# A change to a kernel

A Trainium2 kernel in Tile for eight cores. Each change is traced through the code before it is run; then its result is given, and at the end why.

## The inputs

From the reference program:

~~~python
kernel_name = 'mk_prb_d1_jaxref_r4_402321'
~~~

The reference program's inputs, by name, type and shape, before any split over the cores:

~~~text
L0_attn_x: bfloat16 [2, 4096, 256]
L0_attn_W_el: bfloat16 [256, 24]
L0_attn_b_el: bfloat16 [24]
L0_attn_W_le: bfloat16 [24, 256]
L0_attn_b_le: bfloat16 [256]
L0_ffn_w1: bfloat16 [256, 1024]
L0_ffn_b1: bfloat16 [1024]
L0_ffn_w2: bfloat16 [1024, 256]
L0_ffn_b2: bfloat16 [256]
~~~

## The kernel

This version passes the check below.

~~~python
import math
import ml_dtypes
import numpy as np
import concourse.bass as bass
import concourse.tile as tile
from concourse import mybir
from concourse.libnrt import (
    PhysicalAddress,
    get_dma_mask_from_physical,
    logical_to_physical_core_id,
)
N_CORES = 8
D_MODEL = 256
D_HID = 1024
N_TOK = 8192
TOK = N_TOK // N_CORES
P = 128
NT = TOK // P
NQ = 4
TQ = NT // NQ
NG = NT // 4
QTOK = TQ * P
NB = 24
HB = D_HID // P
CW = D_MODEL + NB
N_WARM = 10
PE = mybir.EngineType.PE
ACT = mybir.EngineType.Activation
DVE = mybir.EngineType.DVE
BF = mybir.dt.bfloat16
F32 = mybir.dt.float32
ALU = mybir.AluOpType
ACTF = mybir.ActivationFunctionType
AX = mybir.AxisListType
POOL = mybir.EngineType.Pool
SP = mybir.EngineType.SP
GOLAY_A = np.array(
    [
        [1, 1, 1, 0, 1, 1, 1, 0, 0, 0, 1, 1],
        [1, 1, 0, 1, 1, 1, 0, 0, 0, 1, 1, 0],
        [1, 0, 1, 1, 1, 0, 0, 0, 1, 1, 0, 1],
        [0, 1, 1, 1, 0, 0, 0, 1, 1, 0, 1, 1],
        [0, 0, 0, 0, 1, 1, 1, 1, 1, 1, 1, 1],
        [1, 1, 1, 1, 0, 0, 0, 0, 0, 0, 0, 0],
        [0, 0, 0, 0, 1, 1, 1, 1, 0, 0, 0, 0],
        [1, 1, 0, 0, 1, 1, 0, 0, 1, 1, 0, 0],
        [1, 0, 1, 0, 1, 0, 1, 0, 1, 0, 1, 0],
        [0, 1, 0, 1, 0, 1, 0, 1, 0, 1, 0, 1],
        [1, 0, 0, 1, 1, 0, 0, 1, 1, 0, 0, 1],
        [0, 1, 1, 0, 0, 1, 1, 0, 0, 1, 1, 0],
    ],
    dtype=np.float32,
)
def input_shard_spec():
    return {}
def _bf16_consts():
    n = np.arange(D_MODEL)
    ang = 2.0 * np.pi * np.outer(n, n) / D_MODEL
    hart = (np.cos(ang) + np.sin(ang)) / 16.0
    hart = hart.reshape(2, P, D_MODEL).transpose(1, 0, 2)
    return np.ascontiguousarray(hart).astype(ml_dtypes.bfloat16)
def _small_consts():
    hmat = np.concatenate([GOLAY_A.T, np.eye(12, dtype=np.float32)], axis=1)
    chk = np.zeros((P, 48), np.float32)
    for t in range(4):
        chk[32 * t : 32 * t + NB, 12 * t : 12 * t + 12] = hmat.T
    packed = np.ascontiguousarray(np.concatenate([np.eye(P), chk], axis=1).astype(ml_dtypes.bfloat16))
    packed = packed.view(np.float32)
    p = np.arange(P)
    e = p[:, None] * 8 + np.arange(8)[None, :]
    sc = np.array([2.0, 4.0, 8.0, 16.0, 32.0])
    inside = e[:, None, :] < (sc * sc)[None, :, None]
    limit = np.where(inside, 0.0, -3.0e38)
    lx = np.log(sc)
    den = 5.0 * np.sum(lx * lx) - np.sum(lx) ** 2
    coef = -(5.0 * lx - np.sum(lx)) / den
    val = e + 1.0
    table = coef[None, :, None] * np.log(val)[:, None, :]
    k = np.stack([p, p + P], axis=1)
    ka = np.abs(np.where(k < 128, k, k - 256)) / 256.0 + 1e-08
    base = np.concatenate([np.pi - ka, np.pi / 2 + ka], axis=1)
    slope = np.concatenate([-1.0 - 0.5 * ka, -1.0 - 0.1 * ka * ka], axis=1)
    quad = np.full((P, 4), -0.2)
    parts = [limit.reshape(P, 40), val, table.reshape(P, 40), base, slope, quad]
    return np.concatenate([packed] + [a.astype(np.float32) for a in parts], axis=1)
def kernel(tc: tile.TileContext, ins: dict, outs: list) -> None:
    nc = tc.nc
    out = outs[0]
    x = ins["L0_attn_x"][:, :, :].rearrange("b s d -> (b s) d")
    hart_d = nc.inline_tensor(_bf16_consts(), name="hart_c")
    cf_np = _small_consts()
    cf_d = nc.inline_tensor(cf_np, name="cf")
    CF = cf_np.shape[1]
    with (
        tc.sbuf_pool(name="sb", bufs=1) as sb,
        tc.psum_pool(name="ps_t", bufs=1) as ps_t,
        tc.psum_pool(name="ps_h", bufs=4) as ps_h,
        tc.psum_pool(name="ps_o", bufs=2) as ps_o,
        tc.psum_pool(name="ps_m", bufs=1) as ps_m,
    ):
        xs = sb.tile([P, 8], BF, name="xs")
        cf = sb.tile([P, CF], F32, name="cf_s")
        xt = [sb.tile([P, n, D_MODEL], BF, name=f"x{i}") for i, n in enumerate((1, 1, TQ, NT - 2 * TQ))]
        def xtile(t):
            return xt[t][:, 0, :] if t < 2 else xt[2][:, t - 2, :] if t < 4 else xt[3][:, t - 4, :]
        def xtiles(a, b):
            return xt[2][:, a - 2 : b - 2, :] if a < 4 else xt[3][:, a - 4 : b - 4, :]
        w1 = [sb.tile([P, 2, D_HID // 2], BF, name=f"w1{i}") for i in range(2)]
        w2 = sb.tile([P, HB, D_MODEL], BF, name="w2")
        hx = sb.tile([P, 2, D_MODEL], BF, name="hx")
        wel = sb.tile([P, 2, NB], BF, name="wel")
        b1r = sb.tile([HB, P], BF, name="b1r")
        belb = sb.tile([P, NB], BF, name="belb")
        w4b = sb.tile([P, D_MODEL], BF, name="w4b")
        w4 = sb.tile([P, D_MODEL], BF, name="w4")
        w1v = ins["L0_ffn_w1"][:, :].rearrange("(c p) h -> p c h", p=P)
        nc.scalar.dma_start(out=xs[:], in_=x[0:4, :].rearrange("r (p e) -> (r p) e", e=8))
        hh = D_HID // 2
        for arm in tc.SwitchCoreId([SP], n=256):
            rank = arm.logical % N_CORES
            xm = x[rank * TOK : (rank + 1) * TOK, :].rearrange("(p t) d -> p t d", t=NT)
            for t in range(TQ):
                nc.sync.dma_start(out=xt[t][:], in_=xm[:, t : t + 1, :])
            nc.sync.dma_start(out=cf[:], in_=cf_d[:, :])
            nc.sync.dma_start(out=xt[2][:], in_=xm[:, TQ : 2 * TQ, :])
            nc.sync.dma_start(out=w1[0][:], in_=w1v[:, :, 0:hh])
            nc.sync.dma_start(out=w1[1][:], in_=w1v[:, :, hh:])
            nc.sync.dma_start(out=xt[3][:], in_=xm[:, 2 * TQ :, :])
        nc.sync.dma_start(out=hx[:], in_=hart_d[:, :, :])
        nc.sync.dma_start(out=w2[:], in_=ins["L0_ffn_w2"][:, :].rearrange("(c p) d -> p c d", p=P))
        nc.sync.dma_start(
            out=belb[:], in_=ins["L0_attn_b_el"][:].rearrange("(o n) -> o n", o=1).broadcast_to([P, NB])
        )
        warm = sb.tile([P, 256], BF, name="warm")
        nc.vector.memset(warm[:], 0.0)
        rowavg = sb.tile([P, P], BF, name="rowavg")
        nc.vector.memset(rowavg[:], 0.0)
        blkavg = sb.tile([P, 4], BF, name="blkavg")
        nc.vector.memset(blkavg[:], 0.0)
        for r in range(4):
            nc.vector.memset(rowavg[32 * r : 32 * r + 32, 32 * r : 32 * r + 32], 1.0 / D_MODEL)
        for b, n in enumerate((1, 2, 8, 32)):
            nc.vector.memset(blkavg[0:n, b : b + 1], 0.25 ** (b + 1))
        ones_b = sb.tile([P, P], BF, name="ones_b")
        nc.vector.memset(ones_b[:], 1.0)
        ones = sb.tile([P, P], F32, name="ones")
        nc.vector.memset(ones[:], 1.0)
        neg_half = sb.tile([P, 4], F32, name="neg_half")
        nc.vector.memset(neg_half[:], -0.5)
        eps = sb.tile([P, 1], F32, name="eps")
        nc.vector.memset(eps[:], 1e-05)
        junk = sb.tile([P, 3], F32, name="junk")
        nc.vector.memset(w4[:], 0.0)
        nc.vector.memset(w4b[:], 0.0)
        bits = [sb.tile([P, 4, 32], BF, name=f"bits{g}") for g in range(NG)]
        for g in range(NG):
            nc.vector.memset(bits[g][:], 1.0)
        nc.gpsimd.dma_start(out=b1r[:], in_=ins["L0_ffn_b1"][:].rearrange("(c p) -> c p", p=P))
        nc.gpsimd.dma_start(out=wel[:], in_=ins["L0_attn_W_el"][:, :].rearrange("(c p) n -> p c n", p=P))
        for t in range(4):
            nc.sync.dma_start(out=w4[32 * t : 32 * t + NB, :], in_=ins["L0_attn_W_le"][:, :])
        for i, b in enumerate(("L0_attn_b_le", "L0_ffn_b2")):
            nc.sync.dma_start(
                out=w4[NB + i : P : 32, :], in_=ins[b][:].rearrange("(o d) -> o d", o=1).broadcast_to([4, D_MODEL])
            )
        o = 0
        def cut(n):
            nonlocal o
            o += n
            return cf[:, o - n : o]
        packed = cut(P // 2 + 24).bitcast(BF)
        ident, chk = packed[:, 0:P], packed[:, P : P + 48]
        limit = cut(40).rearrange("p (b e) -> p b e", b=5)
        val = cut(8)
        table = cut(40)
        base, slope, quad = cut(4), cut(4), cut(4)
        pw = ps_o.tile([P, 512], F32, name="po")
        def warm_up(n):
            for _ in range(n):
                nc.tensor.matmul(pw[:, 0:256], lhsT=warm[:, 0:P], rhs=warm[:], start=True, stop=True)
        xnT = [sb.tile([P, 2, n * P], BF, name=f"xnT{q}") for q, n in enumerate((TQ, TQ, 2 * TQ))]
        mv = [sb.tile([P, 2], F32, name=f"mv{t}") for t in range(2)] + [None] * (NT - 2)
        rstd = [sb.tile([P, 1], F32, name=f"rstd{t}") for t in range(2)] + [None] * (NT - 2)
        mv4 = sb.tile([P, 4, 2], F32, name="mv4")
        rstd4 = sb.tile([P, 4], F32, name="rstd4")
        xn = [sb.tile([P, D_MODEL], BF, name=f"xn{t}") for t in range(NT)]
        mv2 = sb.tile([P, 2, 2], F32, name="mv2b")
        rstd2 = sb.tile([P, 2], F32, name="rstd2b")
        for t in range(2, NT):
            m, r, o = (mv2, rstd2, t - 2) if t < 4 else (mv4, rstd4, t - 4)
            mv[t], rstd[t] = m[:, o, :], r[:, o : o + 1]
        bst = [sb.tile([P, 6], F32, name=f"bst{t}") for t in range(NT)]
        def stats(t):
            nc.vector.bn_stats(out=bst[t][:], in_=xtile(t))
        def aggr(t):
            nc.vector.bn_aggr(out=mv[t][:], in_=bst[t][:])
        def root_act(t):
            nc.scalar.activation(
                out=rstd[t][:], in_=mv[t][:, 1:2], func=ACTF.Abs_reciprocal_sqrt, bias=eps[:], scale=1.0
            )
        def root_pool(r, v, n):
            nc.gpsimd.tensor_scalar(out=r, in0=v, scalar1=1e-05, scalar2=None, op0=ALU.add)
            nc.gpsimd.tensor_tensor(out=r, in0=r, in1=neg_half[:, 0:n], op=ALU.pow)
        def root_eps(t):
            nc.vector.tensor_scalar(out=rstd[t], in0=mv[t][:, 1:2], scalar1=1e-05, scalar2=None, op0=ALU.add)
            nc.gpsimd.tensor_tensor(out=rstd[t], in0=rstd[t], in1=neg_half[:, 0:1], op=ALU.pow)
        def norm(t):
            nc.vector.tensor_scalar(
                out=xn[t][:],
                in0=xtile(t),
                scalar1=mv[t][:, 0:1],
                scalar2=rstd[t][:],
                op0=ALU.subtract,
                op1=ALU.mult,
            )
        def new_pt():
            pt = ps_t.tile([P, 1024], BF, name="pt")
            return pt, pt[:, 0 : 2 * QTOK].rearrange("p (c t) -> p c t", c=2)
        def turn(t, ptv):
            tt = t % TQ
            for c in range(2):
                nc.tensor.transpose(ptv[:, c, tt * P : (tt + 1) * P], xn[t][:, c * P : (c + 1) * P], ident)
        pm = ps_m.tile([P, 512], F32, name="pm")
        mean = sb.tile([P, 5], F32, name="mean")
        xl = sb.tile([P, 5, 8], F32, name="xl")
        above = sb.tile([P, 5, 8], BF, name="above")
        hit = sb.tile([P, 5, 8], F32, name="hit")
        hsum = sb.tile([P, 1], F32, name="hsum")
        dd = sb.tile([P, 1], F32, name="dd")
        arg = sb.tile([P, 4], F32, name="arg")
        sn = sb.tile([P, 4], F32, name="sn")
        g = sb.tile([P, 2], F32, name="g")
        def dim_sums():
            pv = pm[:, 0:40].rearrange("p (b e) -> p b e", b=5)
            for b in range(5):
                lhsT = rowavg[:] if b == 4 else blkavg[:, b : b + 1].broadcast_to([P, P])
                n = 4 if b == 0 else 8
                nc.tensor.matmul(pv[:, b, 0:n], lhsT=lhsT, rhs=xs[:, 0:n], start=True, stop=True)
        def dim_means():
            pv = pm[:, 0:40].rearrange("p (b e) -> p b e", b=5)
            nc.vector.tensor_reduce(out=mean[:, 0:1], in_=pv[:, 0, 0:4], axis=AX.X, op=ALU.add)
            nc.vector.tensor_reduce(out=mean[:, 1:5], in_=pv[:, 1:5, :], axis=AX.X, op=ALU.add)
        def dim_mask():
            nc.gpsimd.tensor_tensor(out=xl[:], in0=xs[:].unsqueeze(1).broadcast_to([P, 5, 8]), in1=limit, op=ALU.add)
        def dim_above():
            nc.vector.tensor_tensor(
                out=above[:], in0=xl[:], in1=mean[:].unsqueeze(2).broadcast_to([P, 5, 8]), op=ALU.is_gt
            )
        def dim_count():
            for e in range(8):
                nc.tensor.matmul(pm[:, 40:45], lhsT=ones_b[:], rhs=above[:, :, e], start=e == 0, stop=e == 7)
        def dim_hit():
            nc.vector.tensor_tensor(
                out=hit[:],
                in0=val.unsqueeze(1).broadcast_to([P, 5, 8]),
                in1=pm[:, 40:45].unsqueeze(2).broadcast_to([P, 5, 8]),
                op=ALU.is_equal,
            )
        def dim_fit():
            hf = hit[:].rearrange("p b e -> p (b e)")
            nc.vector.scalar_tensor_tensor(
                out=hf, in0=hf, scalar=1.0, in1=table, op0=ALU.mult, op1=ALU.mult, accum_out=hsum[:]
            )
            nc.tensor.matmul(pm[:, 45:46], lhsT=ones[:], rhs=hsum[:], start=True, stop=True)
        def dim_clip():
            nc.vector.tensor_scalar(out=dd[:], in0=pm[:, 45:46], scalar1=1.0, scalar2=2.0, op0=ALU.max, op1=ALU.min)
        def horner(c0, c1):
            nc.vector.scalar_tensor_tensor(out=arg[:], in0=c0, scalar=dd[:], in1=c1, op0=ALU.mult, op1=ALU.add)
        hTs = [sb.tile([P, HB, n * P], BF, name=f"hT{q}") for q, n in enumerate((TQ, TQ, 2 * TQ))]
        def place(t):
            q = min(t // TQ, 2)
            return q, slice((t - q * TQ) * P, (t - q * TQ + 1) * P)
        def w1_of(hb, c):
            hh = HB // 2
            return w1[hb // hh][:, c, (hb % hh) * P : (hb % hh + 1) * P]
        def mm1_mul(ph, q, hh, ts):
            for i in range(2):
                for c in range(2):
                    nc.tensor.matmul(
                        ph[:, i, ts], lhsT=w1_of(2 * hh + i, c), rhs=xnT[q][:, c, ts], start=c == 0, stop=c == 1
                    )
        def mm1_act(ph, q, hh):
            for i in range(2):
                hb = 2 * hh + i
                nc.scalar.activation(
                    out=hTs[q][:, hb, :], in_=ph[:, i, :], func=ACTF.Gelu, bias=b1t[:, hb : hb + 1], scale=1.0
                )
        def mm1(q, hh):
            ph = ps_h.tile([P, 2, QTOK], F32, name="ph")
            mm1_mul(ph, q, hh, slice(0, QTOK))
            mm1_act(ph, q, hh)
        def mm1_some(ph, per, hbs, ts):
            n = ts.stop - ts.start
            phv = ph[:].rearrange("p a t -> p (a t)").rearrange("p (i t) -> p i t", t=n)
            for hb in hbs:
                for c in range(2):
                    nc.tensor.matmul(
                        phv[:, hb % per, :], lhsT=w1_of(hb, c), rhs=xnT[2][:, c, ts], start=c == 0, stop=c == 1
                    )
            for hb in hbs:
                nc.scalar.activation(
                    out=hTs[2][:, hb, ts], in_=phv[:, hb % per, :], func=ACTF.Gelu, bias=b1t[:, hb : hb + 1], scale=1.0
                )
        def mm1_pair(hh):
            ph = ps_h.tile([P, 2, QTOK], F32, name="ph")
            mm1_some(ph, 2, range(2 * hh, 2 * hh + 2), slice(0, QTOK))
        def mm1_half(t, hf):
            ph = ps_h.tile([P, 2, QTOK], F32, name="ph")
            mm1_some(ph, 4, range(4 * hf, 4 * hf + 4), slice((t - 4) * P, (t - 3) * P))
        b1t = sb.tile([P, HB], F32, name="b1t")
        nbel = sb.tile([P, NB], F32, name="nbel")
        hg = sb.tile([P, 2, D_MODEL], BF, name="hg")
        hwg = sb.tile([P, 2, NB], BF, name="hwg")
        cm = sb.tile([P, 2, D_MODEL], BF, name="cm")
        lm = sb.tile([P, 2, NB], BF, name="lm")
        cT = [sb.tile([P, P], BF, name=f"cT{g}") for g in range(NG)]
        def golay(gi):
            b = bits[gi]
            bf = b[:].rearrange("p t n -> p (t n)")
            pl = ps_m.tile([P, 512], F32, name="pm")
            plv = pl[:, 0 : 4 * 32].rearrange("p (t n) -> p t n", n=32)
            for t in range(4):
                q, ts = place(4 * gi + t)
                for c in range(2):
                    nc.tensor.matmul(
                        plv[:, t, 0:NB],
                        lhsT=xnT[q][:, c, ts],
                        rhs=lm[:, c, :],
                        start=c == 0,
                        stop=c == 1,
                    )
            nc.vector.tensor_tensor(
                out=b[:, :, 0:NB],
                in0=plv[:, :, 0:NB],
                in1=nbel[:].unsqueeze(1).broadcast_to([P, 4, NB]),
                op=ALU.is_gt,
            )
            yield
            bT = sb.tile([P, P], BF, name=f"bT{gi}")
            pt = ps_m.tile([P, 512], F32, name="pm")[:, 0 : P // 2].bitcast(BF)
            nc.tensor.transpose(pt, bf, ident)
            nc.vector.tensor_copy(out=bT[:], in_=pt)
            yield
            pk = ps_m.tile([P, 512], F32, name="pm")
            nc.tensor.matmul(pk[:, 0:48], lhsT=bT[:], rhs=chk, start=True, stop=True)
            syn = sb.tile([P, 4, 12], BF, name=f"syn{gi}")
            nc.vector.tensor_scalar(
                out=syn[:].rearrange("p t n -> p (t n)"), in0=pk[:, 0:48], scalar1=0.5, scalar2=None, op0=ALU.is_gt
            )
            wt = sb.tile([P, 4], F32, name=f"wt{gi}")
            yield
            nc.vector.tensor_reduce(out=wt[:], in_=syn[:], axis=AX.X, op=ALU.add)
            yield
            nc.vector.scalar_tensor_tensor(
                out=syn[:],
                in0=wt[:].unsqueeze(2).broadcast_to([P, 4, 12]),
                scalar=3.5,
                in1=syn[:],
                op0=ALU.is_le,
                op1=ALU.mult,
            )
            yield
            nc.vector.tensor_tensor(out=b[:, :, 0:12], in0=b[:, :, 0:12], in1=syn[:], op=ALU.not_equal)
            yield
            pt = ps_m.tile([P, 512], F32, name="pm")[:, 0 : P // 2].bitcast(BF)
            nc.tensor.transpose(pt, bf, ident)
            nc.vector.tensor_copy(out=cT[gi][:], in_=pt)
            yield
        def mm2_hb(t, dst, hb, start, stop=False):
            q, ts = place(t)
            nc.tensor.matmul(dst, lhsT=hTs[q][:, hb, ts], rhs=w2[:, hb, :], start=start, stop=stop)
        def mm2_lin(t, dst):
            q, ts = place(t)
            for c in range(2):
                nc.tensor.matmul(dst, lhsT=xnT[q][:, c, ts], rhs=cm[:, c, :], start=False, stop=False)
        def mm2_fix(t, dst, start, stop, d=slice(0, D_MODEL)):
            r = slice(32 * (t % 4), 32 * (t % 4) + 32)
            nc.tensor.matmul(dst, lhsT=cT[t // 4][r, :], rhs=w4[r, d], start=start, stop=stop)
        chunks = [(0, 2)] + [(t, t + 1) for t in range(2, NT)]
        osb = [sb.tile([P, b - a, D_MODEL], BF, name=f"o{a}") for a, b in chunks]
        otile = [osb[k][:, t - a, :] for k, (a, b) in enumerate(chunks) for t in range(a, b)]
        def new_po():
            return ps_o.tile([P, TQ, D_MODEL], F32, name="po")
        def add_x(t, po):
            nc.vector.tensor_tensor(out=otile[t], in0=po[:, t % TQ, :], in1=xtile(t), op=ALU.add)
        def mm2_rest(t, po):
            dst = po[:, t % TQ, :]
            mm2_lin(t, dst)
            for hb in range(HB):
                mm2_hb(t, dst, hb, False, hb == HB - 1)
        t0, t1 = slice(0, P), slice(P, 2 * P)
        COLS = (slice(0, D_MODEL // 2), slice(D_MODEL // 2, D_MODEL))
        with tc.manual_schedule(engines={PE, ACT, DVE, POOL}):
            nc.scalar.activation(out=junk[:, 0:1], in_=eps[:], func=ACTF.Abs_reciprocal_sqrt)
            warm_up(N_WARM)
            dim_sums()
            warm_up(6)
            stats(0)
            aggr(0)
            root_act(0)
            dim_means()
            stats(1)
            dim_mask()
            norm(0)
            aggr(1)
            root_act(1)
            dim_above()
            pt0, ptv0 = new_pt()
            turn(0, ptv0)
            nc.scalar.copy(out=xnT[0][:, :, t0], in_=ptv0[:, :, t0])
            nc.scalar.activation(out=junk[:, 1:2], in_=eps[:], func=ACTF.Sin)
            dim_count()
            warm_up(1)
            stats(2)
            norm(1)
            turn(1, ptv0)
            dim_hit()
            aggr(2)
            root_pool(rstd[2], mv[2][:, 1:2], 1)
            phs0 = [ps_h.tile([P, 2, QTOK], F32, name="ph") for hh in range(HB // 2)]
            mm1_mul(phs0[0], 0, 0, t0)
            dim_fit()
            ptb = pm[:, 256 : 256 + HB // 2].bitcast(BF)
            nc.tensor.transpose(ptb, b1r[:], ident[0:HB, 0:HB])
            mm1_mul(phs0[1], 0, 1, t0)
            stats(3)
            nc.vector.tensor_copy(out=xnT[0][:, :, t1], in_=ptv0[:, :, t1])
            dim_clip()
            aggr(3)
            horner(quad, slope)
            root_eps(3)
            horner(arg[:], base)
            nc.scalar.activation(out=sn[:], in_=arg[:], func=ACTF.Sin, scale=1.0)
            nc.scalar.activation(out=junk[:, 2:3], in_=eps[:], func=ACTF.Gelu)
            nc.gpsimd.tensor_tensor(out=g[:], in0=sn[:, 0:2], in1=sn[:, 2:4], op=ALU.mult)
            nc.vector.tensor_copy(out=b1t[:], in_=ptb)
            norm(2)
            norm(3)
            for hh in range(2):
                mm1_mul(phs0[hh], 0, hh, t1)
                mm1_act(phs0[hh], 0, hh)
            mm1_mul(phs0[2], 0, 2, slice(0, QTOK))
            mm1_act(phs0[2], 0, 2)
            pt1, ptv1 = new_pt()
            turn(2, ptv1)
            mm1_mul(phs0[3], 0, 3, slice(0, QTOK))
            mm1_act(phs0[3], 0, 3)
            hwp = pm[:, 64 : 64 + 2 * NB].rearrange("p (c n) -> p c n", c=2)
            for kb in range(2):
                for jb in range(2):
                    nc.tensor.matmul(
                        hwp[:, kb, :],
                        lhsT=hx[:, jb, kb * P : (kb + 1) * P],
                        rhs=wel[:, jb, :],
                        start=jb == 0,
                        stop=jb == 1,
                    )
            nc.vector.tensor_copy(out=xnT[1][:, :, t0], in_=ptv1[:, :, t0])
            turn(3, ptv1)
            for kb in range(2):
                nc.vector.tensor_scalar(
                    out=hg[:, kb, :], in0=hx[:, kb, :], scalar1=g[:, kb : kb + 1], scalar2=None, op0=ALU.mult
                )
            nc.vector.tensor_copy(out=xnT[1][:, :, t1], in_=ptv1[:, :, t1])
            nc.vector.tensor_tensor(
                out=hwg[:], in0=hwp, in1=g[:].unsqueeze(2).broadcast_to([P, 2, NB]), op=ALU.mult
            )
            def filtered(dst, src):
                for jb in range(2):
                    for kb in range(2):
                        nc.tensor.matmul(
                            dst[:, jb, :],
                            lhsT=hx[:, kb, jb * P : (jb + 1) * P],
                            rhs=src[:, kb, :],
                            start=kb == 0,
                            stop=kb == 1,
                        )
            ph4 = new_po()
            mm1_mul(ph4, 1, 0, t0)
            pc = new_po()
            filtered(pc, hg)
            lmp = pm[:, 128 : 128 + 2 * NB].rearrange("p (c n) -> p c n", c=2)
            filtered(lmp, hwg)
            mm1_mul(ph4, 1, 0, t1)
            ph5 = new_pt()[0][:].bitcast(F32).rearrange("p (i t) -> p i t", i=2)
            mm1_mul(ph5, 1, 1, slice(0, QTOK))
            mm1_act(ph5, 1, 1)
            mm1_act(ph4, 1, 0)
            nc.gpsimd.tensor_scalar(out=nbel[:], in0=belb[:], scalar1=-1.0, scalar2=None, op0=ALU.mult)
            stats(4)
            stats(5)
            nc.vector.tensor_copy(out=lm[:], in_=lmp)
            aggr(4)
            aggr(5)
            root_pool(rstd4[:, 0:2], mv4[:, 0:2, 1], 2)
            nc.vector.tensor_copy(out=cm[:, 0, :], in_=pc[:, 0, :])
            nc.vector.tensor_copy(out=cm[:, 1, :], in_=pc[:, 1, :])
            g0 = golay(0)
            next(g0)
            po = new_po()
            def mm2_both(hb):
                for t in range(2):
                    mm2_hb(t, po[:, t, :], hb, hb == 0 and t == 0)
            mm1(1, 2)
            mm2_both(0)
            stats(6)
            stats(7)
            next(g0)
            aggr(6)
            aggr(7)
            root_pool(rstd4[:, 2:4], mv4[:, 2:4, 1], 2)
            nc.gpsimd.tensor_copy(out=w4b[32:64, :], in_=w4[32:64, :])
            norm(4)
            norm(5)
            for hb in range(1, 4):
                mm2_both(hb)
            next(g0)
            mm1(1, 3)
            next(g0)
            next(g0)
            next(g0)
            mm2_both(4)
            pt4, ptv4 = new_pt()
            turn(4, ptv4)
            turn(5, ptv4)
            nc.vector.tensor_copy(out=xnT[2][:, :, 0:QTOK], in_=ptv4)
            mm2_both(5)
            mm2_both(6)
            norm(6)
            next(g0)
            norm(7)
            mm2_both(7)
            mm2_lin(0, po[:, 0, :])
            pt6 = ps_m.tile([P, 512], F32, name="pm")[:, 0:QTOK].bitcast(BF).rearrange("p (c t) -> p c t", c=2)
            turn(6, pt6)
            mm2_lin(1, po[:, 1, :])
            turn(7, pt6)
            nc.vector.tensor_copy(out=xnT[2][:, :, QTOK:], in_=pt6)
            po2 = new_po()
            po3 = new_pt()[0][:].bitcast(F32).rearrange("p (c d) -> p c d", c=2)
            mm2_fix(0, po[:, 0, :], False, False)
            mm2_fix(2, po2[:, 0, :], True, False)
            mm2_fix(3, po3[:, 1, :], True, False)
            nc.tensor.matmul(po[:, 1, :], lhsT=cT[0][:], rhs=w4b[:], start=False, stop=True)
            for t in range(2):
                add_x(t, po)
            mm2_lin(2, po2[:, 0, :])
            for hb in range(4):
                mm2_hb(2, po2[:, 0, :], hb, False)
            mm1_pair(0)
            g1 = golay(1)
            next(g1)
            mm1_pair(1)
            next(g1)
            for hb in range(4, HB):
                mm2_hb(2, po2[:, 0, :], hb, False, hb == HB - 1)
            next(g1)
            next(g1)
            mm1_pair(2)
            next(g1)
            next(g1)
            add_x(2, po2)
            mm2_rest(3, po3)
            next(g1)
            add_x(3, po3)
            mm1_pair(3)
            pos = [new_po(), new_po()]
            pos.append(ps_m.tile([P, 512], F32, name="pm")[:].rearrange("p (c d) -> p c d", c=2))
            pos.append(new_pt()[0][:].bitcast(F32).rearrange("p (c d) -> p c d", c=2))
            for t in range(4, NT - 1):
                mm2_fix(t, pos[t - 4][:, t % TQ, :], True, False)
            mm2_rest(4, pos[0])
            add_x(4, pos[0])
            for hf in range(2):
                mm1_half(6, hf)
            mm2_rest(5, pos[1])
            add_x(5, pos[1])
            mm1_half(7, 0)
            mm2_rest(6, pos[2])
            add_x(6, pos[2])
            mm1_half(7, 1)
            last = NT - 1
            q, ts = place(last)
            for d, po in zip(COLS, (pos[3], new_po())):
                dst = po[:, 0, 0 : D_MODEL // 2]
                mm2_fix(last, dst, True, False, d)
                for c in range(2):
                    nc.tensor.matmul(dst, lhsT=xnT[q][:, c, ts], rhs=cm[:, c, d], start=False, stop=False)
                for hb in range(HB):
                    nc.tensor.matmul(dst, lhsT=hTs[q][:, hb, ts], rhs=w2[:, hb, d], start=False, stop=hb == HB - 1)
                nc.vector.tensor_tensor(out=otile[last][:, d], in0=dst, in1=xtile(last)[:, d], op=ALU.add)
        groups = [[(1, 8)]] * 3 + [[(1, 4), (4, 8)]] * 4
        parts = [(k, lo, hi) for k in range(len(chunks)) for lo, hi in groups[k]]
        recv = [
            sb.tile([P, hi - lo, chunks[k][1] - chunks[k][0], D_MODEL], BF, name=f"recv{k}_{lo}") for k, lo, hi in parts
        ]
        outv = out[:, :, :].rearrange("b s d -> (b s) d").rearrange("(r p t) d -> p r t d", r=N_CORES, p=P)
        with tc.collective(
            replica_groups=[list(range(N_CORES))], shared_outs=[r[:] for r in recv], sems=len(parts)
        ) as cc:
            for arm in tc.SwitchCoreId([POOL, SP], n=256):
                rank = arm.logical % N_CORES
                phys0 = logical_to_physical_core_id(arm.logical - rank, arm.node_id_4, trn_type="TRN2")
                pa0 = PhysicalAddress.from_phys(phys0, node_id=arm.node_id_4)
                if rank == 0:
                    cc.wait_entry_barrier(synchronizes=[r[:] for r in recv])
                    for i, (k, lo, hi) in enumerate(parts):
                        a, b = chunks[k]
                        if lo == 1:
                            nc.sync.dma_start(out=outv[:, 0, a:b, :], in_=osb[k][:])
                        cols = COLS if b == NT else (slice(0, D_MODEL),)
                        n_in = 0
                        for r in range(lo, hi):
                            ps = logical_to_physical_core_id(arm.logical - rank + r, arm.node_id_4, trn_type="TRN2")
                            n_in += bin(get_dma_mask_from_physical(ps, phys0)).count("1")
                        cc.wait_inc(cc.sems[i], n_in * len(cols), acquire=[recv[i][:]])
                        nc.sync.dma_start(out=outv[:, lo:hi, a:b, :], in_=recv[i][:])
                else:
                    mask = get_dma_mask_from_physical(arm.pa.phys, phys0)
                    for i, (k, lo, hi) in enumerate(parts):
                        if not lo <= rank < hi:
                            continue
                        for d in COLS if chunks[k][1] == NT else (slice(0, D_MODEL),):
                            cc.remote_dma(
                                recv[i][:, rank - lo, :, d],
                                osb[k][:, :, d],
                                remote_sem=cc.sems[i],
                                pid=pa0.pnc,
                                routing_id=pa0.rid,
                                dma_engine_mask=mask,
                            )
~~~

## The check

Each version is built for the chip and then run in the instruction-level simulator with its race detector on. The run must end, and the outputs must be finite and agree with the reference within bounds. A version can fail by a data race, a semaphore race, a deadlock, NaN or inf, wrong values, a read of memory that it has not written, or a refusal by the build. The simulator fills memory that was never written with NaN and refuses most reads of bytes that still belong to an earlier tile. Tile gives a tile its slot at its first write; tiles of one tag take their slots in the order in which the code first writes them, while other ready work may be reordered; a deadlock over slots is found when the kernel is built.

## Change 1, to the kernel above

~~~diff
--- before.py
+++ after.py
@@ -157,11 +157,10 @@
             nc.vector.memset(bits[g][:], 1.0)
         nc.gpsimd.dma_start(out=b1r[:], in_=ins["L0_ffn_b1"][:].rearrange("(c p) -> c p", p=P))
         nc.gpsimd.dma_start(out=wel[:], in_=ins["L0_attn_W_el"][:, :].rearrange("(c p) n -> p c n", p=P))
-        for t in range(4):
-            nc.sync.dma_start(out=w4[32 * t : 32 * t + NB, :], in_=ins["L0_attn_W_le"][:, :])
+        nc.sync.dma_start(out=w4[0:NB, :], in_=ins["L0_attn_W_le"][:, :])
         for i, b in enumerate(("L0_attn_b_le", "L0_ffn_b2")):
             nc.sync.dma_start(
-                out=w4[NB + i : P : 32, :], in_=ins[b][:].rearrange("(o d) -> o d", o=1).broadcast_to([4, D_MODEL])
+                out=w4[NB + i : NB + i + 1, :], in_=ins[b][:].rearrange("(o d) -> o d", o=1)
             )
         o = 0
         def cut(n):
@@ -493,6 +492,8 @@
             aggr(4)
             aggr(5)
             root_pool(rstd4[:, 0:2], mv4[:, 0:2, 1], 2)
+            for r in (32, 64):
+                nc.gpsimd.tensor_copy(out=w4[r : r + 32, :], in_=w4[0:32, :])
             nc.vector.tensor_copy(out=cm[:, 0, :], in_=pc[:, 0, :])
             nc.vector.tensor_copy(out=cm[:, 1, :], in_=pc[:, 1, :])
             g0 = golay(0)
@@ -509,7 +510,8 @@
             aggr(6)
             aggr(7)
             root_pool(rstd4[:, 2:4], mv4[:, 2:4, 1], 2)
-            nc.gpsimd.tensor_copy(out=w4b[32:64, :], in_=w4[32:64, :])
+            for dst in (w4[96:128, :], w4b[32:64, :]):
+                nc.gpsimd.tensor_copy(out=dst, in_=w4[0:32, :])
             norm(4)
             norm(5)
             for hb in range(1, 4):
@@ -567,7 +569,7 @@
             pos = [new_po(), new_po()]
             pos.append(ps_m.tile([P, 512], F32, name="pm")[:].rearrange("p (c d) -> p c d", c=2))
             pos.append(new_pt()[0][:].bitcast(F32).rearrange("p (c d) -> p c d", c=2))
-            for t in range(4, NT - 1):
+            for t in range(4, 6):
                 mm2_fix(t, pos[t - 4][:, t % TQ, :], True, False)
             mm2_rest(4, pos[0])
             add_x(4, pos[0])
@@ -576,19 +578,20 @@
             mm2_rest(5, pos[1])
             add_x(5, pos[1])
             mm1_half(7, 0)
-            mm2_rest(6, pos[2])
-            add_x(6, pos[2])
-            mm1_half(7, 1)
-            last = NT - 1
-            q, ts = place(last)
-            for d, po in zip(COLS, (pos[3], new_po())):
+            def mm2_cols(t, po, d):
+                q, ts = place(t)
                 dst = po[:, 0, 0 : D_MODEL // 2]
-                mm2_fix(last, dst, True, False, d)
+                mm2_fix(t, dst, True, False, d)
                 for c in range(2):
                     nc.tensor.matmul(dst, lhsT=xnT[q][:, c, ts], rhs=cm[:, c, d], start=False, stop=False)
                 for hb in range(HB):
                     nc.tensor.matmul(dst, lhsT=hTs[q][:, hb, ts], rhs=w2[:, hb, d], start=False, stop=hb == HB - 1)
-                nc.vector.tensor_tensor(out=otile[last][:, d], in0=dst, in1=xtile(last)[:, d], op=ALU.add)
+                nc.vector.tensor_tensor(out=otile[t][:, d], in0=dst, in1=xtile(t)[:, d], op=ALU.add)
+            mm2_cols(6, pos[2], COLS[0])
+            mm1_half(7, 1)
+            mm2_cols(6, pos[3], COLS[1])
+            mm2_cols(7, new_po(), COLS[0])
+            mm2_cols(7, new_po(), COLS[1])
         groups = [[(1, 8)]] * 3 + [[(1, 4), (4, 8)]] * 4
         parts = [(k, lo, hi) for k in range(len(chunks)) for lo, hi in groups[k]]
         recv = [
@@ -608,7 +611,7 @@
                         a, b = chunks[k]
                         if lo == 1:
                             nc.sync.dma_start(out=outv[:, 0, a:b, :], in_=osb[k][:])
-                        cols = COLS if b == NT else (slice(0, D_MODEL),)
+                        cols = COLS if a >= 6 else (slice(0, D_MODEL),)
                         n_in = 0
                         for r in range(lo, hi):
                             ps = logical_to_physical_core_id(arm.logical - rank + r, arm.node_id_4, trn_type="TRN2")
@@ -620,7 +623,7 @@
                     for i, (k, lo, hi) in enumerate(parts):
                         if not lo <= rank < hi:
                             continue
-                        for d in COLS if chunks[k][1] == NT else (slice(0, D_MODEL),):
+                        for d in COLS if chunks[k][0] >= 6 else (slice(0, D_MODEL),):
                             cc.remote_dma(
                                 recv[i][:, rank - lo, :, d],
                                 osb[k][:, :, d],
~~~

### Trace

1. The diff, hunk by hunk:
 - The `w4` loads: one DMA of `L0_attn_W_le` into rows 0:24, one row each into 24 and 25, where four strided copies stood.
 - After `root_pool(rstd4[:, 0:2], ...)`: two Pool copies, `w4[0:32]` to 32:64 and 64:96.
 - After the second `root_pool`: Pool copies `w4[0:32]` to `w4[96:128]` and to `w4b[32:64]`.
 - The early `mm2_fix` loop: t in 4, 5 only, where it was 4, 5, 6.
 - The tail: `mm2_cols(t, po, d)`; tile 6 by column halves in `pos[2]` (tag pm) and `pos[3]` (tag pt), tile 7 in two `new_po()`.
 - Collective, receiver and sender: the two-column split now applies where the chunk start is `>= 6`.

2. `w4` contents. `nc.vector.memset(w4[:], 0.0)` covers 128 rows and comes before the DMAs in the code, so Tile orders DMA after memset. Rows 0:24 hold W_le. `NB + i : NB + i + 1` gives row 24 (`b_le`) for i=0 and row 25 (`b2`) for i=1. Rows 26:31 stay zero. Shapes: destination [1, 256], source `"(o d) -> o d"` with o=1, also [1, 256]. Block 0 is what each of the four blocks held before, since the old stride-32 row writes started at 24 and 25 too.

3. Are blocks 1, 2 and 3 written before they are read? Readers in code order: `mm2_fix(0, ...)` rows 0:32, `mm2_fix(2, ...)` rows 64:96, `mm2_fix(3, ...)` rows 96:128, then t=4 rows 0:32, t=5 rows 32:64, t=6 rows 64:96, t=7 rows 96:128. Copies to 32:64 and 64:96 stand before `g0 = golay(0)`; the copy to 96:128 stands after `stats(7)`. All precede `mm2_fix(0, ...)`, so Tile sees write then read. The last reader, t=7, finds block 3. Even a missed block would be zero, not NaN, but none is missed.

4. `w4b`: the full-K matmul `lhsT=cT[0][:], rhs=w4b[:]` needs tile 1's rows at 32:64 and zeros elsewhere. The memset zeroes all, the Pool copy puts block 0's contents into 32:64. Same values as before, when block 1 was its source.

5. Is a Pool copy with input at partitions 0:32 and output at 32, 64 or 96 legal? Both sides are SBUF, BF, 32 rows by 256, starting on quadrant boundaries; no PSUM operand, which would be forbidden to Pool. The Trainium skill on the GPSIMD engine says core k works on its own 16 partitions in ordinary compute and gives no rule refusing different start partitions for input and output; for VectorE the held model allows outputs in another quadrant. The semantics of a shifted Pool copy are therefore the least documented point here. An operand's start address is stated per operand on the SBUF page, with the partition start inside it and one shared channel count, which fits a shift.

6. Pool after Pool: could one copy read another's output on a different core? The GPSIMD page warns that a Pool instruction reading partitions that a different core wrote just before can be stale. Every source is `w4[0:32, :]`, written only by DVE memset and DMA. The destinations 32:64, 64:96, 96:128 and `w4b[32:64]` are disjoint, and no later Pool instruction reads them. Neighbours are `root_pool` on `rstd4`, a different tile. The old chain through `w4[32:64]` is gone, and the new one contains no Pool-to-Pool read through these bytes.

7. Can the Pool copies block forever? POOL is in `manual_schedule`, so its order is fixed. The copies wait for the memset and three SP DMAs, which depend on nothing from Pool. The following Pool op, `root_pool(rstd4[:, 2:4], ...)`, only starts later. No cycle.

8. PSUM slots. Pools take 1 + 4 + 2 + 1 = 8 banks, unchanged. Tag po: `pos[0]` and `pos[1]` get first writes at `mm2_fix(4)` and `mm2_fix(5)`; `add_x(4)` and `add_x(5)` release them. The third (`mm2_cols(7, new_po(), COLS[0])`) takes the slot freed by `add_x(4)`, the fourth the slot freed by `add_x(5)`. Both adds are ahead on DVE and need only earlier PE work. Tag pm: `pos[2]` follows g1's last tile, read by the copy into `cT[1]` at the seventh `next(g1)`; the seven are all issued earlier. Tag pt: `pos[3]` follows `po3`, freed by `add_x(3)`. First writes now come later, in an order that is consistent in each tag.

9. The halves by hand. `mm2_cols(6, pos[2], COLS[0])`: `place(6)` gives q=2, ts=256:384; dst is `po[:, 0, 0:128]`. `mm2_fix` has start=True, two linear matmuls follow, then hb 0 to 7 with stop at 7. Each half is alone in its bank, so its `first_mm` clears nobody else's bits. `hTs[2][:, :, 256:384]` was filled by `mm1_half(6, 0)` and `(6, 1)`. Both halves of tile 7 come after `mm1_half(7, 1)`, which completes ts=384:512 for hb 4 to 7. The first half reads `w2[:, hb, 0:128]`, the second 128:256; adds write `otile[6][:, d]` and `otile[7][:, d]`, covering all 256 columns. 

10. Names: `mm2_both` closes over kernel-level `po`, but its last call is long before; `mm2_cols` has `po` as a parameter. `last`, `q`, `ts` at kernel level have no later use. `mm2_fix` takes `d` as its fifth argument, as passed.

11. Semaphore counts. Chunks are (0,2), (2,3), ..., (7,8). `a >= 6` holds for k=5 and k=6; the sender's `chunks[k][0] >= 6` selects the same two. Chunk 5 has parts (1,4) and (4,8): each rank in range sends two DMAs, and rank 0 waits `n_in * 2`. Do two DMAs on one semaphore let a wait pass early? The wait is for the sum of all increments of all senders of that part, so only complete arrival meets it. k=4 (a=5) remains 1 on both sides. `sems=len(parts)` = 3 + 8 = 11, unchanged. Destination `recv[i][:, rank - lo, :, d]` and source `osb[k][:, :, d]` are both [128, 1, 128].

12. Weighing: values, slots, counts and orders all close. The riskiest new access is the quadrant-shifting Pool copy from `w4[0:32]`, closed by quadrant-aligned 32-row SBUF operands, sources that Pool never writes, and reads that come only later, at `mm2_fix` and the `w4b` matmul. The forecast is a pass, with the remaining doubt on that shifted copy.

Verdict before the run: it passes the check (chance of passing: 88 in 100).

### Result

The version passed the check.

## Why change 1 passed

A near version read memory that it had not written, or went out of bounds:

~~~text
concourse.bass_interp.WorkerFailure: Worker process crashed during simulation: 1 (exit code 1), 2 (exit code 1), 3 (exit code 1), 4 (exit code 1), 5 (exit code 1), 6 (exit code 1), 7 (exit code 1), 8 (exit code 1)
Worker 1 raised ValueError: w4_123: access pattern [[8192, 4], [1, 6144]] at element offset 0, with 2-byte elements, spans bytes [0, 12288) of each partition, counted from the tensor's first byte there, but the tensor's bytes there are [0, 512). On trn2 a run past the end does not wrap into the next partition: it lands on whatever is allocated after the tensor in the same one. Keep the access inside the tensor, or allocate one tensor that covers the whole range
[cut]
~~~

From that version to this one:

~~~diff
--- before.py
+++ after.py
@@ -158,11 +158,8 @@
         nc.gpsimd.dma_start(out=b1r[:], in_=ins["L0_ffn_b1"][:].rearrange("(c p) -> c p", p=P))
         nc.gpsimd.dma_start(out=wel[:], in_=ins["L0_attn_W_el"][:, :].rearrange("(c p) n -> p c n", p=P))
-        nc.sync.dma_start(
-            out=w4[:].rearrange("(t n) d -> t n d", t=4)[:, 0:NB, :],
-            in_=ins["L0_attn_W_le"][:, :].rearrange("(o n) d -> o n d", o=1).broadcast_to([4, NB, D_MODEL]),
-        )
+        nc.sync.dma_start(out=w4[0:NB, :], in_=ins["L0_attn_W_le"][:, :])
         for i, b in enumerate(("L0_attn_b_le", "L0_ffn_b2")):
             nc.sync.dma_start(
-                out=w4[NB + i : P : 32, :], in_=ins[b][:].rearrange("(o d) -> o d", o=1).broadcast_to([4, D_MODEL])
+                out=w4[NB + i : NB + i + 1, :], in_=ins[b][:].rearrange("(o d) -> o d", o=1)
             )
         o = 0
@@ -496,4 +493,6 @@
             aggr(5)
             root_pool(rstd4[:, 0:2], mv4[:, 0:2, 1], 2)
+            for r in (32, 64):
+                nc.gpsimd.tensor_copy(out=w4[r : r + 32, :], in_=w4[0:32, :])
             nc.vector.tensor_copy(out=cm[:, 0, :], in_=pc[:, 0, :])
             nc.vector.tensor_copy(out=cm[:, 1, :], in_=pc[:, 1, :])
@@ -512,5 +511,6 @@
             aggr(7)
             root_pool(rstd4[:, 2:4], mv4[:, 2:4, 1], 2)
-            nc.gpsimd.tensor_copy(out=w4b[32:64, :], in_=w4[32:64, :])
+            for dst in (w4[96:128, :], w4b[32:64, :]):
+                nc.gpsimd.tensor_copy(out=dst, in_=w4[0:32, :])
             norm(4)
             norm(5)
~~~

The place that could most easily have broken is the load of `w4`. Four row blocks must hold the same 26 rows, and a single DMA that fills them through a split view is wrong.

The near version wrote `w4[:].rearrange("(t n) d -> t n d", t=4)[:, 0:NB, :]`. That makes dim 0 a step of 32 rows, 32 × 256 = 8192 elements, count 4. The 24 rows become a later dim, merged to [1, 6144]. The message reads it as 6144 × 2 = 12288 bytes inside one partition, while `w4` has 256 × 2 = 512. The rule, from the message and the Trainium skill on DMA, is that partitions come from dim 0 alone.

This version writes `w4[0:NB, :]`: dim 0 steps one row, 24 times, and each partition gets 512 bytes. The other blocks come from `nc.gpsimd.tensor_copy(out=w4[r : r + 32, :], in_=w4[0:32, :])` for 32 and 64, and from `for dst in (w4[96:128, :], w4b[32:64, :])`. All four stand before `mm2_fix(0, ...)`, and the memset gives rows 26 to 31 zeros.

The Pool copies read only `w4[0:32]`, which no Pool instruction writes. The column split is matched by `a >= 6` and `chunks[k][0] >= 6`.

The trace in hindsight. The forecast was right. Steps 2 and 3 decided it: the contents of block 0, and every copy ahead of its reader; step 11 closes the counts for the two-column sends. Step 2 gives the shapes of the single-row loads but did not name the partition rule that the near version broke.

Step 5 rested partly on a guess about Pool copies with shifted start partitions; the pass settles this for the build and the simulator, while a chip is not run. Step 6 is sound also when cores are counted from the operand's start: all sources are `w4[0:32]`, written by DVE and DMA. Step 8's slots recount correctly: 1 + 4 + 2 + 1 = 8 banks. Two remarks are inexact, without effect on the forecast. Step 1 says that four strided copies stood at the `w4` loads, but the old code had four plain copies of 24 rows and two row loads with a step of 32. Step 8 says that first writes now come later, which holds for `pos[2]`, while `pos[3]` is first written just after `mm1_half(7, 1)` in both versions.

To carry over. When one DMA is to fill several partition blocks of an SBUF tile, check that its access pattern steps partitions in dim 0 only; where on-chip copies replicate a block instead, check that each precedes its first reader.
